# Graph attention layer followed by a top-two routed mixture of experts

A Trainium2 kernel in raw Bass, and a series of changes to it. Each change is traced through the code, then its result is given.

The kernel software-pipelines B batches through `iterations`, whose `body` runs 32 groups per trip on the tensor, scalar and vector engines: batch i is in attention, while i + 1 is prepared and batches i - 1 to i - 4 go through projection, normalisation, routing and record placement. The tensor engine accumulates into PSUM buffers such as `side_ps`, the scalar and vector engines evacuate them, the pool does additions and indirect scatters, and the sync and scalar queues move data between SBUF and DRAM scratch. `place_records` and `scatter_records` write token records to `rec_dram`, grouped by expert. After the batch loop a tile table is built, each expert tile is loaded and run through two matmul layers, and its rows are scattered to `y_dram`, from which the sync queue loads each token's two rows. All ordering between engines and transfers comes from counted semaphores such as `slot_dve`, `rec_in`, `rec_stored` and `rank_mm`.

## The inputs

The reference program's inputs, by name, type and shape:

~~~text
x: float32 [8, 1024, 128]
adj: int32 [1024, 1024]
L0_gnn_Wq: float32 [128, 128]
L0_gnn_bq: float32 [128]
L0_gnn_Wk: float32 [128, 128]
L0_gnn_bk: float32 [128]
L0_gnn_Wv: float32 [128, 128]
L0_gnn_bv: float32 [128]
L0_gnn_Wo: float32 [128, 128]
L0_gnn_bo: float32 [128]
L0_gnn_gamma: float32 [128]
L0_gnn_beta: float32 [128]
L0_ffn_Wg: float32 [128, 8]
L0_ffn_bg: float32 [8]
L0_ffn_bias: float32 [8]
L0_ffn_W1: float32 [8, 128, 256]
L0_ffn_b1: float32 [8, 256]
L0_ffn_W2: float32 [8, 256, 128]
L0_ffn_b2: float32 [8, 128]
~~~

## The kernel

This version passes the check below. Parts that the changes do not touch are left out, as marked.

~~~python
from contextlib import ExitStack
import numpy as np
import concourse.bass as bass
from concourse import mybir
F32 = mybir.dt.float32
F32R = mybir.dt.float32r
BF16 = mybir.dt.bfloat16
I32 = mybir.dt.int32
ALU = mybir.AluOpType
ACT = mybir.ActivationFunctionType
AX_X = mybir.AxisListType.X
P = 128
HEADS = 4
DH = P // HEADS
GROUPS = 32
LAG = 3
EPS = 1e-5
E_HI = float(np.exp(np.float32(10.0)))
E_LO = float(np.exp(np.float32(-10.0)))
FAR = 1.0e30
NO_EDGE = -float(2.0 ** 60)
ADDED = (0, 2, 4, 6)
BOUNDED = (1, 3, 5, 7)
STEPS = 19
TILE = 512
RANKS = 10
def at_least(eng, sem, value):
    if isinstance(value, int) and value <= 0:
        return
    eng.wait_ge(sem, value)
def gnn_moe_kernel(nc, x, adjT, WqT, WkT, WvT, WoT, bq, bk, bv, bo, gamma, beta,
                   Wg, bg, bias, W1, b1, W2, b2, out):
    B, N, F = x.shape[0], adjT.shape[0], WqT.shape[0]
    KT = N // P
    HALF = N // 2
    E = Wg.shape[1]
    HID = W1.shape[2]
    NH = HID // P
    T = B * N
    REC = F + 2 * E
    REGION = T + TILE
    TILES = 2 * T // TILE + E
    AREAS = 2 * E
    SCALE = float(1.0 / np.sqrt(np.float32(DH)))
    ctx = ExitStack()
    with ctx:
        def sb(name, shape, dt=F32):
            return ctx.enter_context(nc.sbuf_tensor(name, shape, dt))
        def ps(name, shape, dt=F32):
            return ctx.enter_context(nc.psum_tensor(name, shape, dt))
        def sem(name):
            return ctx.enter_context(nc.semaphore(name))
        xn_dram = nc.dram_tensor("xn_scratch", [B, P, KT * F], F32, kind="Internal").ap()
        x1_dram = nc.dram_tensor("x1_scratch", [B, P, KT * F], F32, kind="Internal").ap()
        x3_dram = nc.dram_tensor("x3_scratch", [B, P, KT * F], F32, kind="Internal").ap()
        rec_dram = nc.dram_tensor("rec_scratch", [E * REGION + E * TILE, REC], F32, kind="Internal").ap()
        y_dram = nc.dram_tensor("y_scratch", [2 * T + AREAS * TILE, F], F32, kind="Internal").ap()
        pick_dram = nc.dram_tensor("pick_scratch", [TILES, E], F32, kind="Internal").ap()
        q_dram, k_dram = (nc.dram_tensor(f"{n}_scratch", [4, DH, HEADS, N], F32, kind="Internal").ap() for n in "qk")
        den_dram = nc.dram_tensor("den_scratch", [HEADS, KT, HALF], F32, kind="Internal").ap()
        rden_dram = nc.dram_tensor("rden_scratch", [HEADS, KT, HALF], F32, kind="Internal").ap()
# ... lines 62 to 122 left out
        def part(*shape):
            size = int(np.prod(shape))
            at = taken[0]
            taken[0] += size
            assert taken[0] <= room.shape[1]
            v = room[:, at:at + size]
            return v if len(shape) == 1 else v.rearrange("p (a b) -> p a b", a=shape[0])
# ... lines 130 to 223 left out
        def back(k, u, n):
            return (k, u - n) if u >= n else (k - 1, u - n + 4)
        FILLS = 12 + KT
        TABLE = 10 + E
        block = ctx.enter_context(nc.Block())
        def iterations(eng, body, last=B - 2):
            def step(i):
                body(i, att=i < B, pre=i + 1 < B, first=1 <= i <= B, second=2 <= i <= B + 1,
                     third=3 <= i <= B + 2, fourth=i >= 4)
            for i in range(5):
                step(i)
            with eng.Fori(5, last + 1) as i:
                body(i, att=True, pre=True, first=True, second=True, third=True, fourth=True)
            for i in range(last + 1, B + 4):
                step(i)
        @block.sync
        def _(sp):
            def load_xpre(j):
                at_least(sp, xn_done, KT * j)
                sp.dma_start(xpre[:].rearrange("p t f -> p (t f)"),
                             x[bass.ds(j, 1)].rearrange("a p n -> p (a n)")).then_inc(xpre_in, 16)
            def store_parts(j, half, n):
                sp.wait_ge(pre_dve, 6 * j + 3 + 2 * n + half)
                cols = slice(half * HALF, (half + 1) * HALF)
                for row, src in enumerate(((q_hi, q_lo, q_hi, q_lo), (k_hi, k_hi, k_lo, k_lo))[n]):
                    sp.dma_start((q_dram, k_dram)[n][row, :, :, cols].rearrange("d h n -> h d n"),
                                 src[:, cols if n == 0 else slice(None)].bitcast(F32)).then_inc((q_stored, k_stored)[n][half], 16)
            def stack_q(j, half):
                sp.wait_ge(q_stored[half], 64 * j + 64)
                cols = slice(half * HALF, (half + 1) * HALF)
                sp.dma_start(qstack[:, :, cols].bitcast(F32),
                             q_dram[:, :, :, cols].rearrange("r d h n -> (r d) h n")).then_inc(q_in[half], 16)
            def stack_k(j, half):
                sp.wait_ge(k_stored[half], 64 * j + 64)
                cols = slice(half * HALF, (half + 1) * HALF)
                sp.dma_start(kstack[:, :, cols].bitcast(F32),
                             k_dram[:, :, :, cols].rearrange("r d h n -> (r d) h n")).then_inc(k_in[half], 16)
            def hand_v(j, half):
                at_least(sp, pv_done, GROUPS * (j - 1) + 24 + 8 * half)
                sp.dma_start(vfull[:, 4 * half:4 * half + 4, :], vnew[:, 4 * half:4 * half + 4, :]).then_inc(v_in[half], 16)
            def store_xn(j):
                sp.wait_ge(xn_done, KT * j + KT)
                sp.dma_start(xn_dram[bass.ds(j, 1)].rearrange("a p n -> p (a n)"),
                             xn[:].rearrange("p t f -> p (t f)")).then_inc(xn_stored, 16)
# ... lines 268 to 285 left out
            store_parts(0, 0, 1)
            store_parts(0, 1, 1)
            stack_k(0, 0)
            hand_v(0, 0)
            def body(i, att, pre, first, second, third, fourth):
                if att:
                    hand_v(i, 1)
                    stack_k(i, 1)
                    stack_q(i, 1)
                if first:
                    if second:
                        sp.wait_ge(o_done, 2 * (i - 2) + 2)
                    sp.wait_ge(xn_stored, 16 * (i - 1) + 16)
                    sp.dma_start(xnpost[:].rearrange("p t f -> p (t f)"),
                                 xn_dram[bass.ds(i - 1, 1)].rearrange("a p n -> p (a n)")).then_inc(post_in, 16)
                if pre:
                    store_xn(i + 1)
                    if not isinstance(i, int) or i + 2 < B:
                        load_xpre(i + 2)
# ... lines 305 to 307 left out
                if second:
                    sp.wait_ge(x1_done, 2 * (i - 2) + 2)
                    sp.dma_start(x1_dram[bass.ds(i - 2, 1)].rearrange("a p n -> p (a n)"),
                                 x1[:].rearrange("p t f -> p (t f)")).then_inc(x1_stored, 16)
                if first:
                    sp.dma_start(xpost[:].rearrange("p t f -> p (t f)"),
                                 x[bass.ds(i - 1, 1)].rearrange("a p n -> p (a n)")).then_inc(xpost_in, 16)
                if pre:
                    store_parts(i + 1, 0, 1)
                    stack_k(i + 1, 0)
                    hand_v(i + 1, 0)
                if second:
                    sp.wait_ge(x3_done, KT * (i - 2) + KT)
                    sp.dma_start(x3_dram[bass.ds(i - 2, 1)].rearrange("a p n -> p (a n)"),
                                 x3[:].rearrange("p t f -> p (t f)")).then_inc(x3_stored, 16)
                if pre:
                    store_parts(i + 1, 1, 1)
            iterations(sp, body, last=B - 3)
            sp.wait_ge(x1_stored, 16 * B)
            sp.wait_ge(idle_stored, 16 * E)
            sp.wait_ge(tail_made, 2)
            sp.wait_ge(table_dve, TABLE)
            for e in range(E):
                row = nc.values_load(tail_i[0:1, e:e + 1], engines=[mybir.EngineType.SP],
                                     min_val=e * REGION, max_val=e * REGION + T)
                sp.dma_start(rec_dram[bass.ds(row, TILE)].rearrange("(a p) r -> p a r", p=P), tail_fill
                             ).then_inc(tail_stored, 16)
            sp.dma_start(pick_dram.rearrange("(a t) e -> a (t e)", a=1),
                         pick.rearrange("p t e -> p (t e)")[0:1]).then_inc(pick_stored, 16)
            sp.wait_ge(tail_stored, 16 * E)
            sp.wait_ge(pick_stored, 16)
            sp.wait_ge(rec_stored, 32 * KT * B)
            def load_tile(k, u):
                t = 4 * k + u
                e = nc.values_load(expert_i[0:1, bass.ds(t, 1)], engines=[mybir.EngineType.SP], min_val=0, max_val=E - 1)
                row = nc.values_load(start_i[0:1, bass.ds(t, 1)], engines=[mybir.EngineType.SP],
                                     min_val=0, max_val=E * REGION + (E - 1) * TILE)
                at_least(sp, y_dve, 16 * k + 4 * u - 12)
                sp.dma_start(w1_t[u], W1[bass.ds(e, 1)].rearrange("a p n -> p (a n)")).then_inc(tile_in[u], 16)
                sp.dma_start(w2_t[u], W2[bass.ds(e, 1)].rearrange("a p n -> p (a n)")).then_inc(tile_in[u], 16)
                sp.dma_start(b1_t[u], b1[bass.ds(e, 1)].rearrange("a p n -> p (a n)")).then_inc(tile_in[u], 16)
                sp.dma_start(b2_t[u], b2[bass.ds(e, 1)].to_broadcast([P, F])).then_inc(tile_in[u], 16)
                sp.dma_start(pick2_t[u].rearrange("p (c e) -> p c e", e=E),
                             pick_dram[bass.ds(t, 1)].unsqueeze(1).to_broadcast([P, 2, E])).then_inc(tile_in[u], 16)
                sp.dma_start(rec_t[u], rec_dram[bass.ds(row, TILE)].rearrange("(a p) r -> p a r", p=P)).then_inc(tile_in[u], 16)
            for u in range(4):
                load_tile(0, u)
# ... lines 355 to 361 left out
            for u in range(4):
                sp.wait_ge(y_stored[u], 64 * (TILES // 4))
            for j in range(B):
                if j >= 4:
                    sp.wait_ge(out_stored[j % 4], 16 * (j // 4))
                for c, y in enumerate((y_1st[j % 4], y_2nd[j % 4])):
                    at = j * N + c * T
                    sp.dma_start(y.rearrange("p (t f) -> p t f", f=F),
                                 y_dram[at:at + N].rearrange("(t p) f -> p t f", p=P)).then_inc(sum_in[j % 4], 16)
        @block.tensor
        def _(pe):
# ... lines 373 to 420 left out
            def before_prepare(j, u):
                if u == 0:
                    at_least(pe, pre_dve, 6 * j)
                elif u <= 2:
                    pe.wait_ge(pre_act, 6 * j + u)
                else:
                    pe.wait_ge(pre_dve, 6 * j + u - 2)
            def project(j, half):
                pe.wait_ge(sum_done, 3 * (2 * j + half) + 3)
                for t in range(4):
                    tile = 4 * half + t
                    mm = pe.matmul(side_ps[:, t * P:(t + 1) * P], ctxn[:, tile * P:(tile + 1) * P], wo[:],
                                   start=True, stop=True)
                mm.then_inc(o_mm, 1)
            def turn_x3(j, half):
                pe.wait_ge(x3_done, KT * j + 4 * half + 4)
                for t in range(4):
                    mm = pe.transpose(side_ps[:, t * P:(t + 1) * P], x3[:, 4 * half + t, :], ident[:])
                mm.then_inc(g_mm, 1)
            def logits(j):
                pe.wait_ge(x3T_done, 2 * j + 2)
                for t in range(KT):
                    mm = pe.matmul(side_ps[:, t * E:(t + 1) * E], x3T[:, t * P:(t + 1) * P], wg_sb[:],
                                   start=True, stop=True)
                mm.then_inc(g_mm, 1)
            def ranks(j):
                pe.wait_ge(count_dve, RANKS * j + RANKS)
                pe.matmul(side_ps[:, KT * E:2 * KT * E], tri[:], chosen[:].rearrange("p t e -> p (t e)"),
                          start=True, stop=False)
                pe.matmul(side_ps[:, KT * E:2 * KT * E], ones[:], before[:, 0:KT, :].rearrange("p t e -> p (t e)"),
                          start=False, stop=True).then_inc(rank_mm, 1)
            pe.wait_ge(fills, FILLS)
            pe.wait_ge(wproj_in, 16 * 5)
# ... lines 454 to 456 left out
            pe.wait_ge(fill_dve, KT + len(BOUNDED) + 1)
            def body(i, att, pre, first, second, third, fourth):
                for g in range(GROUPS):
                    if att:
# ... lines 461 to 512 left out
                            before_prepare(i + 1, 7)
                        prepare(i + 1, 7)
                    if g == 31 and second:
                        if pre:
                            pe.wait_ge(pre_dve, 6 * (i + 1) + 6)
                        else:
                            pe.wait_ge(x3T_done, 2 * (i - 2) + 1)
                        turn_x3(i - 2, 1)
            iterations(pe, body)
            pe.wait_ge(slot_dve, 6 * B)
            pe.matmul(side_ps[:, 0:E], ones[:], before[:, KT, :], start=True, stop=True).then_inc(rank_mm, 1)
            def turn_records(k, u):
                pe.wait_ge(tile_in[u], 96 * k + 96)
                at_least(pe, xT_done, 4 * k + u)
                for a in range(4):
                    mm = pe.transpose(side_ps[:, a * P:(a + 1) * P], rec_t[u][:, a, 0:F], ident[:])
                mm.then_inc(xT_mm, 1)
            def hidden_units(k, u):
                t, s = 4 * k + u, u % 2
                pe.wait_ge(xT_done, t + 1)
                at_least(pe, hid_done, NH * (t - 1))
                for h in range(NH):
                    mm = pe.matmul(score_ps[:, s, h, :], w1_t[u][:, h * P:(h + 1) * P], xT_t[s], start=True, stop=True)
                mm.then_inc(hid_mm, 1)
            def tile_output(k, u):
                t, s = 4 * k + u, u % 2
                pe.wait_ge(hid_done, NH * (t + 1))
                at_least(pe, y_dve, 4 * (t - 1))
                for a in range(4):
                    for h in range(NH):
                        mm = pe.matmul(ctx_ps[:, s, a * F:(a + 1) * F], hidden[:, s, h, a * P:(a + 1) * P],
                                       w2_t[u][:, h * F:(h + 1) * F], start=(h == 0), stop=(h == NH - 1))
                mm.then_inc(y_mm, 1)
# ... lines 546 to 564 left out
        def _(act):
            def exponentials(i, g):
                G = GROUPS * i + g
                act.wait_ge(qk_done, G + 1)
                at_least(act, clip_done, G - 1)
                act.activation(exps[:, g % 2].rearrange("p h n -> p (h n)"),
                               score_ps[:, g % 2].rearrange("p h n -> p (h n)"), ACT.Exp,
                               scale=SCALE).then_inc(exp_done, 1)
            def copy_context(i, half, kt):
                act.wait_ge(pv_done, GROUPS * i + 16 * half + 2 * kt + 2)
                if kt % 2 == 0:
                    at_least(act, product_done, 8 * (i - 1) + 4 * half + kt // 2 + 1)
                act.activation(ctxu[:, KT * half + kt, :], ctx_ps[:, kt % 2, :], ACT.Copy).then_inc(ctx_out, 1)
            def copy_sums(i, half):
                U = 2 * i + half
                act.wait_ge(pv_done, 16 * (U + 1))
                at_least(act, den_stored, 64 * U)
                act.activation(den[:], den_ps[:], ACT.Copy).then_inc(den_out, 1)
            def store_sums(i, half):
                U = 2 * i + half
                act.wait_ge(den_out, U + 1)
                at_least(act, den_in, 16 * U)
                for h in range(HEADS):
                    row = 64 * (1 - h // 2) + DH * (h % 2)
                    act.dma_start(den_dram[h], den[row:row + KT, :]).then_inc(den_stored, 16)
            def load_sums(i, half):
                U = 2 * i + half
                act.wait_ge(den_stored, 64 * (U + 1))
                at_least(act, rden_done, U)
                act.dma_start(den_sq[:], den_dram.rearrange("h j (a n) -> (h j a) n", n=P)).then_inc(den_in, 16)
            def store_reciprocals(i, half):
                U = 2 * i + half
                act.wait_ge(rden_done, U + 1)
                at_least(act, rdenB_in, 16 * U)
                act.dma_start(rden_dram.rearrange("h j (a n) -> (h j a) n", n=P), rden_sq[:]).then_inc(rden_stored, 16)
            def spread_reciprocals(i, half):
                U = 2 * i + half
                if isinstance(U, int) and U == 0:
                    act.wait_ge(idle_stored, 16 * E)
                act.wait_ge(rden_stored, 16 * (U + 1))
                at_least(act, sum_done, 3 * U)
                act.dma_start(rdenB[:].rearrange("p j n -> p (j n)"),
                              rden_dram.rearrange("h j n -> h (j n)").unsqueeze(1).to_broadcast([HEADS, DH, KT * HALF])
                              ).then_inc(rdenB_in, 16)
            def normalise(n, j, src, dst, done, tiles):
                for t in tiles:
                    act.activation(dst[:, t, :], src[:, t, :], ACT.Identity, bias=shift[n][:, t:t + 1],
                                   scale=rstd[n][:, t:t + 1]).then_inc(done, 1)
            def first_norm(j, tiles):
                act.wait_ge(norm_ready[0], 4 * j + 4)
                at_least(act, pre_mm, 8 * (j - 1) + 2)
                at_least(act, xn_stored, 16 * j)
                normalise(0, j, xpre, xn, xn_done, tiles)
            def evacuate(j, u):
                act.wait_ge(pre_mm, 8 * j + u + 1)
                if u < 2:
                    act.activation(xnT[:, u * 512:(u + 1) * 512], side_ps[:], ACT.Copy).then_inc(pre_act, 1)
                else:
                    half, n = u % 2, u // 2 - 2
                    at_least(act, (q_in, k_in)[n][half], 16 * j)
                    if n == 1:
                        at_least(act, k_stored[1 - half], 64 * (j + half))
                    act.activation((q_hi[:, half * HALF:(half + 1) * HALF], k_hi[:])[n], side_ps[:], ACT.Identity,
                                   bias=(bq_c, bk_c)[n][:, 0:1]).then_inc(pre_act, 1)
            def copy_turned(j, half):
                act.wait_ge(g_mm, 3 * j + half + 1)
                act.activation(x3T[:, half * 512:(half + 1) * 512], side_ps[:], ACT.Copy).then_inc(x3T_done, 1)
            act.dma_start(wo[:], WoT).then_inc(consts_in, 16)
            act.dma_start(wg_sb[:], Wg).then_inc(consts_in, 16)
# ... lines 634 to 641 left out
            def body(i, att, pre, first, second, third, fourth):
                for g in range(GROUPS):
# ... lines 644 to 669 left out
                            store_reciprocals(i - 1, 1)
                        if g == 12:
                            spread_reciprocals(i - 1, 1)
                    if pre:
                        if g in (2, 3, 4, 5):
                            first_norm(i + 1, (2 * g - 4, 2 * g - 3))
                        if g in (6, 8, 14, 17, 23, 28):
                            evacuate(i + 1, {6: 0, 8: 1, 14: 4, 17: 5, 23: 6, 28: 7}[g])
                    if second:
                        if g in (9, 10):
                            act.wait_ge(norm_ready[1], 4 * (i - 2) + 4)
                            normalise(1, i - 2, attn, attn, ln2_done, range(4 * (g - 9), 4 * (g - 8)))
                        if g in (23, 24):
                            act.wait_ge(norm_ready[2], 4 * (i - 2) + 4)
                            at_least(act, g_mm, 3 * (i - 2))
                            at_least(act, x3_stored, 16 * (i - 2))
                            normalise(2, i - 2, x1, x3, x3_done, range(4 * (g - 23), 4 * (g - 22)))
                        if g == 26:
                            at_least(act, g_mm, 3 * (i - 2))
                            copy_turned(i - 2, 0)
                        if g == 31:
                            copy_turned(i - 2, 1)
                    if fourth and g == 5:
                        at_least(act, rec_stored, 32 * KT * (i - 4))
                        act.wait_ge(x3_stored, 16 * (i - 4) + 16)
                        act.dma_start(rec[:, :, 0:F], x3_dram[bass.ds(i - 4, 1)].rearrange("a p (t f) -> p (a t) f", f=F)
                                      ).then_inc(rec_in, 16)
                    if third and g == 17:
                        act.wait_ge(top_dve, STEPS * (i - 3) + 12)
                        act.activation(ed[:], dm[:], ACT.Exp).then_inc(ed_done, 1)
            iterations(act, body)
            def copy_turned_records(k, u):
                t = 4 * k + u
                act.wait_ge(xT_mm, t + 1)
                at_least(act, hid_mm, t - 1)
                act.activation(xT_t[u % 2], side_ps[:], ACT.Copy).then_inc(xT_done, 1)
            def relus(k, u):
                t, s = 4 * k + u, u % 2
                act.wait_ge(hid_mm, t + 1)
                at_least(act, y_mm, t - 1)
                for h in range(NH):
                    act.activation(hidden[:, s, h, :], score_ps[:, s, h, :], ACT.Relu,
                                   bias=b1_t[u][:, h:h + 1]).then_inc(hid_done, 1)
# ... lines 713 to 728 left out
        def _(dve):
            def clip(i, g):
                half, kt = g // 16, g % 16 // 2
                G = GROUPS * i + g
# ... lines 733 to 742 left out
            def statistics(n, j, src):
# ... lines 744 to 752 left out
                dve.wait_ge(stats[n], 4 * j + 2)
                dve.scalar_tensor_tensor(mdif2[n][:], mdif[n][:], 0.25, mdif[n][:], ALU.mult, ALU.mult).then_inc(stats[n], 1)
                dve.wait_ge(stats[n], 4 * j + 3)
                dve.scalar_tensor_tensor(var[n][:], vsum[n][:], 1.0 / F, mdif2[n][:], ALU.mult, ALU.add
                                         ).then_inc(stats[n], 1)
            def evacuate(j, u):
                if u < 4:
                    dve.wait_ge(pre_mm, 8 * j + u + 1)
                    at_least(dve, v_in[u - 2], 16 * j)
                    dve.tensor_tensor(vnew[:, 4 * (u - 2):4 * (u - 1), :],
                                      side_ps[:].rearrange("p (t f) -> p t f", t=4),
                                      bv_b[:].unsqueeze(1).to_broadcast([P, 4, F]), ALU.add).then_inc(pre_dve, 1)
                else:
                    half, n = u % 2, u // 2 - 2
                    cols = slice(half * HALF, (half + 1) * HALF)
                    dve.wait_ge(pre_act, 6 * j + u - 1)
                    dve.scalar_tensor_tensor((q_lo[:, cols], k_lo[:])[n], side_ps[:], (bq_c, bk_c)[n][:, 0:1],
                                             (q_hi[:, cols], k_hi[:])[n].bitcast(F32),
                                             ALU.add, ALU.subtract).then_inc(pre_dve, 1)
            def turn_over(j, half):
                U = 2 * j + half
                dve.wait_ge(den_in, 16 * (U + 1))
                at_least(dve, rden_stored, 16 * U)
                dve.reciprocal(rden_sq[:], den_sq[:]).then_inc(rden_done, 1)
            def divide_contexts(j, half, n):
                U = 2 * j + half
                if n == 0:
                    dve.wait_ge(rdenB_in, 16 * (U + 1))
                    dve.wait_ge(ctx_out, 8 * (U + 1))
                kts = slice(2 * n, 2 * n + 2)
                dve.tensor_tensor(rdenB[:, kts, :], ctxu[:, KT * half + 2 * n:KT * half + 2 * n + 2, :],
                                  rdenB[:, kts, :], ALU.mult).then_inc(product_done, 1)
            def residual(j, half):
                dve.wait_ge(o_mm, 2 * j + half + 1)
                dve.wait_ge(xnb_done, j + 1)
                at_least(dve, x1_done, 2 * j)
                dve.tensor_tensor(attn[:, 4 * half:4 * half + 4, :], side_ps[:].rearrange("p (t f) -> p t f", t=4),
                                  xnpost[:, 4 * half:4 * half + 4, :], ALU.add).then_inc(o_done, 1)
# ... lines 791 to 838 left out
            def count_tokens(j):
                dve.wait_ge(top_dve, STEPS * j + 13)
                at_least(dve, rank_mm, j)
                at_least(dve, count_dve, RANKS * j)
                dve.tensor_tensor(chosen[:], oh1[:], oh2[:], ALU.add).then_inc(count_dve, 1)
                dve.tensor_copy(before[:, 0, :], before[:, KT, :]).then_inc(count_dve, 1)
                for t in range(KT):
                    dve.wait_ge(count_dve, RANKS * j + 2 + t)
                    dve.tensor_tensor(before[:, t + 1, :], before[:, t, :], chosen[:, t, :], ALU.add).then_inc(count_dve, 1)
            def place_records(j):
                dve.wait_ge(rank_mm, j + 1)
                dve.wait_ge(top_dve, STEPS * j + STEPS)
                at_least(dve, slot_dve, 6 * j)
                at_least(dve, rec_stored, 32 * KT * j)
                dve.tensor_tensor(slot[:], side_ps[:, KT * E:2 * KT * E].rearrange("p (t e) -> p t e", e=E),
                                  region0[:].unsqueeze(1).to_broadcast([P, KT, E]), ALU.add)
                dve.tensor_copy(rec[:, :, F:F + E], comb[:])
                dve.scalar_tensor_tensor(rec[:, :, F + E:REC], oh2[:], float(T),
                                         token[:].unsqueeze(2).to_broadcast([P, KT, E]),
                                         ALU.mult, ALU.add).then_inc(slot_dve, 1)
                dve.wait_ge(slot_dve, 6 * j + 1)
                dve.tensor_scalar(token[:], token[:], float(N), None, ALU.add)
                dve.tensor_tensor(in1[:], slot[:], oh1[:], ALU.mult).then_inc(slot_dve, 1)
                dve.tensor_tensor(in2[:], slot[:], oh2[:], ALU.mult).then_inc(slot_dve, 1)
                dve.wait_ge(slot_dve, 6 * j + 3)
                dve.tensor_reduce(slot_f[:, 0, :], in1[:], AX_X, ALU.add).then_inc(slot_dve, 1)
                dve.tensor_reduce(slot_f[:, 1, :], in2[:], AX_X, ALU.add).then_inc(slot_dve, 1)
                dve.wait_ge(slot_dve, 6 * j + 5)
                dve.tensor_copy(slot_i[:], slot_f[:]).then_inc(slot_dve, 1)
            dve.wait_ge(xpre_in, 16)
            statistics(0, 0, xpre)
            for t in range(KT):
                dve.wait_ge(adj_in, 16 * KT)
                if t in ADDED:
                    dve.tensor_scalar(addmask[:, ADDED.index(t), :], adj_sb[:, t, :].bitcast(I32), 0.0, NO_EDGE,
                                      ALU.is_equal, ALU.mult).then_inc(fill_dve, 1)
                else:
                    dve.tensor_scalar(clipmask[:, BOUNDED.index(t), :], adj_sb[:, t, :].bitcast(I32), 0.0, E_HI,
                                      ALU.not_equal, ALU.mult).then_inc(fill_dve, 1)
            dve.wait_ge(fill_dve, KT)
            for m in range(len(BOUNDED)):
                dve.tensor_scalar(clipmask[:, m, :], clipmask[:, m, :], E_LO, None, ALU.max).then_inc(fill_dve, 1)
            dve.wait_ge(wproj_in, 16 * 5)
            dve.wait_ge(consts_in, 16 * 8)
# ... lines 883 to 888 left out
            def body(i, att, pre, first, second, third, fourth):
                for g in range(GROUPS):
# ... lines 891 to 895 left out
                        if g in (1, 3, 5, 7):
                            divide_contexts(i - 1, 0, g // 2)
                        if g == 7:
                            turn_over(i - 1, 1)
                        if g == 20:
                            residual(i - 1, 0)
                        if g in (16, 18, 20, 22):
                            divide_contexts(i - 1, 1, g // 2 - 8)
                    if fourth and g == 1:
                        place_records(i - 4)
                    if third:
                        if 1 <= g <= 13:
                            top_step(i - 3, g)
                        if g == 16:
                            count_tokens(i - 3)
                        if 18 <= g <= 23:
                            top_step(i - 3, g - 4)
                    if second:
                        if g == 3:
# ... lines 915 to 928 left out
            at = lambda v, n: v.unsqueeze(1).to_broadcast([P, n, E])
            dve.wait_ge(rank_mm, B + 1)
            dve.wait_ge(tail_made, 5)
            dve.wait_ge(product_done, 8 * B)
            dve.tensor_copy(total, side_ps[:, 0:E]).then_inc(table_dve, 1)
            dve.wait_ge(table_dve, 1)
            dve.tensor_tensor(tail_f, total, region0[:], ALU.add)
            dve.tensor_tensor(more, total.unsqueeze(2).to_broadcast([P, E, T // TILE]),
                              bounds.unsqueeze(1).to_broadcast([P, E, T // TILE]), ALU.is_gt).then_inc(table_dve, 1)
            dve.wait_ge(table_dve, 2)
            dve.tensor_copy(tail_i, tail_f)
# ... lines 940 to 947 left out
            dve.tensor_tensor(reached, index_t.unsqueeze(2).to_broadcast([P, TILES, E]), at(upto, TILES), ALU.is_ge)
            dve.tensor_scalar(beyond, index_t, upto[:, E - 1:E], None, ALU.subtract).then_inc(table_dve, 1)
            dve.wait_ge(table_dve, 4 + E)
            dve.tensor_tensor(weighed, reached, at(step_of, TILES), ALU.mult)
# ... lines 952 to 956 left out
            dve.tensor_reduce(start_f, weighed, AX_X, ALU.add)
            dve.tensor_scalar(expert_f, expert_f, float(E - 1), None, ALU.min).then_inc(table_dve, 1)
            dve.wait_ge(table_dve, 6 + E)
            dve.tensor_tensor(weighed, beyond.unsqueeze(2).to_broadcast([P, TILES, E]), at(index_e, TILES),
# ... lines 961 to 967 left out
            def finish_tile(k, u):
# ... lines 969 to 974 left out
                dve.tensor_tensor(y_t[u], ctx_ps[:, s, :].rearrange("p (a f) -> p a f", a=4),
                                  b2_t[u].unsqueeze(1).to_broadcast([P, 4, F]), ALU.add).then_inc(y_dve, 1)
                dve.wait_ge(y_dve, 4 * t + 2)
                dve.tensor_copy(row_t[u], wd_t[s][:, :, 1]).then_inc(y_dve, 1)
                for a in range(4):
                    ins = dve.tensor_scalar(y_t[u][:, a, :], y_t[u][:, a, :], wd_t[s][:, a, 0:1], None, ALU.mult)
# ... lines 981 to 993 left out
        def _(pool):
# ... lines 995 to 998 left out
            pool.iota(rank[:], pattern=[[-1, E]], base=E, channel_multiplier=0,
                      allow_small_or_imprecise_dtypes=True).then_inc(fills, 1)
            pool.memset(ones[:], 1.0).then_inc(fills, 1)
            pool.memset(before[:, KT, :], 0.0).then_inc(fills, 1)
            pool.iota(region0[:], pattern=[[REGION, E]], base=0, channel_multiplier=0,
                      allow_small_or_imprecise_dtypes=True).then_inc(fills, 1)
            pool.iota(token[:], pattern=[[P, KT]], base=0, channel_multiplier=1,
                      allow_small_or_imprecise_dtypes=True).then_inc(fills, 1)
            pool.wait_ge(fills, 9)
            pool.affine_select(out=tri[:], in_=ones[:], compare_op=ALU.is_gt, fill=0.0, base=0,
                               pattern=[[1, P]], channel_multiplier=-1).then_inc(fills, 1)
            pool.affine_select(out=ident[:], in_=ident[:], compare_op=ALU.not_equal, fill=1.0, base=0,
                               pattern=[[-1, P]], channel_multiplier=1).then_inc(fills, 1)
            for t in range(KT):
                pool.memset(onehot[:, t, t:t + 1], 1.0).then_inc(fills, 1)
            pool.wait_ge(fills, 11 + KT)
            pool.tensor_copy(ident16[:], ident[:]).then_inc(fills, 1)
            def fill(records, area, made):
                pool.memset(records, 0.0).then_inc(made, 1)
                pool.wait_ge(made, 1)
                pool.iota(records[:, :, F + E:REC], pattern=[[P, 4], [TILE, E]], base=2 * T + area * TILE,
                          channel_multiplier=1, allow_small_or_imprecise_dtypes=True).then_inc(made, 1)
            fill(idle_fill, E, idle_made)
            def scale_and_shift(n, j, used):
                pool.wait_ge(stats[n], 4 * j + 4)
                at_least(pool, used, KT * j)
                pool.tensor_tensor(veps[n][:], var[n][:], eps8[:], ALU.add).then_inc(norm_ready[n], 1)
                pool.wait_ge(norm_ready[n], 4 * j + 1)
                pool.tensor_tensor(rstd[n][:], veps[n][:], mhalf8[:], ALU.pow).then_inc(norm_ready[n], 1)
                pool.wait_ge(norm_ready[n], 4 * j + 2)
                pool.tensor_tensor(nm[n][:], mean2[n][:], rstd[n][:], ALU.mult).then_inc(norm_ready[n], 1)
                pool.wait_ge(norm_ready[n], 4 * j + 3)
                pool.tensor_tensor(shift[n][:], nm[n][:], mhalf8[:], ALU.mult).then_inc(norm_ready[n], 1)
            pool.wait_ge(fills, FILLS)
            scale_and_shift(0, 0, xn_done)
            scale_and_shift(0, 1, xn_done)
            pool.wait_ge(consts_in, 16 * 8)
            def sum_key_tiles(j, half):
                U = 2 * j + half
                pool.wait_ge(product_done, 4 * (U + 1))
                pool.tensor_tensor(rdenB[:, 0:4, :], rdenB[:, 0:4, :], rdenB[:, 4:8, :], ALU.add).then_inc(sum_done, 1)
                pool.wait_ge(sum_done, 3 * U + 1)
                pool.tensor_tensor(rdenB[:, 0:2, :], rdenB[:, 0:2, :], rdenB[:, 2:4, :], ALU.add).then_inc(sum_done, 1)
                pool.wait_ge(sum_done, 3 * U + 2)
                at_least(pool, o_mm, 2 * (j - 1) + half + 1)
                pool.tensor_tensor(ctxn[:, half * HALF:(half + 1) * HALF], rdenB[:, 0, :], rdenB[:, 1, :], ALU.add
                                   ).then_inc(sum_done, 1)
            def scatter_records(j, tiles):
                for t in tiles:
                    for n in range(2):
                        pool.indirect_dma_start(rec_dram, bass.IndirectOffsetOnAxis(ap=slot_i[:, n, t:t + 1], axis=0),
                                                rec[:, t, :], None
                                                ).then_inc(rec_stored, 16)
            def prepare_table():
                pool.wait_ge(product_done, 8 * B)
                pool.wait_ge(sum_done, 6 * B)
                fill(tail_fill, 0, tail_made)
                for v, step in ((index_t, 1), (index_e, 1), (bounds, TILE)):
                    pool.iota(v, pattern=[[step, v.shape[1]]], base=0, channel_multiplier=0,
                              allow_small_or_imprecise_dtypes=True).then_inc(tail_made, 1)
            def body(i, att, pre, first, second, third, fourth):
                wide = lambda v: v[:].unsqueeze(1).to_broadcast([P, KT, F])
                if isinstance(i, int) and i == B + 3:
                    prepare_table()
                if second:
                    scale_and_shift(1, i - 2, ln2_done)
                if first:
                    sum_key_tiles(i - 1, 0)
                if fourth:
                    pool.wait_ge(fills, FILLS)
                    pool.wait_ge(slot_dve, 6 * (i - 4) + 6)
                    pool.wait_ge(rec_in, 16 * (i - 4) + 16)
                    scatter_records(i - 4, (0, 1))
                if first:
                    pool.wait_ge(post_in, 16 * (i - 1) + 16)
                    pool.tensor_tensor(xnpost[:], xnpost[:], wide(bo_b), ALU.add).then_inc(xnb_done, 1)
                if second:
                    pool.wait_ge(ln2_done, KT * (i - 2) + KT)
                    pool.tensor_tensor(attn[:], attn[:], wide(gamma_b), ALU.mult).then_inc(x1_done, 1)
                    pool.wait_ge(x1_done, 2 * (i - 2) + 1)
                    pool.wait_ge(xpb_done, (i - 2) + 1)
                    at_least(pool, x3_done, KT * (i - 2))
                    at_least(pool, x1_stored, 16 * (i - 2))
                    pool.tensor_tensor(x1[:], attn[:], xpost[:], ALU.add).then_inc(x1_done, 1)
                if fourth:
                    scatter_records(i - 4, (2, 3))
                if second:
                    scale_and_shift(2, i - 2, x3_done)
                if first:
                    pool.wait_ge(xpost_in, 16 * (i - 1) + 16)
                    pool.tensor_tensor(xpost[:], xpost[:], wide(beta_b), ALU.add).then_inc(xpb_done, 1)
                    sum_key_tiles(i - 1, 1)
                if fourth:
                    scatter_records(i - 4, (4, 5, 6, 7))
                if pre and (not isinstance(i, int) or i + 2 < B):
                    scale_and_shift(0, i + 2, xn_done)
            iterations(pool, body, last=B - 3)
            def pick_weights(k, u):
                pool.wait_ge(tile_in[u], 96 * k + 96)
                pool.tensor_tensor(picked[u % 2], rec_t[u][:, :, F:REC],
                                   pick2_t[u].unsqueeze(1).to_broadcast([P, 4, 2 * E]), ALU.mult).then_inc(picked_done, 1)
            def scatter_outputs(k, last):
                for u in range(4):
                    pool.wait_ge(y_dve, 4 * (4 * k + u) + 4)
                    if u < 3:
                        pick_weights(k, u + 1)
                    elif not last:
                        pick_weights(k + 1, 0)
                    for a in range(4):
                        pool.indirect_dma_start(y_dram, bass.IndirectOffsetOnAxis(ap=row_t[u][:, a:a + 1], axis=0),
                                                y_t[u][:, a, :], None).then_inc(y_stored[u], 16)
            pick_weights(0, 0)
            with pool.Fori(0, TILES // 4 - 1) as k:
                scatter_outputs(k, False)
            scatter_outputs(TILES // 4 - 1, True)
_INS = ["x", "adjT", "WqT", "WkT", "WvT", "WoT", "bq", "bk", "bv", "bo", "gamma", "beta",
        "Wg", "bg", "bias", "W1", "b1", "W2", "b2"]
def kernel(x, adj, L0_gnn_Wq, L0_gnn_bq, L0_gnn_Wk, L0_gnn_bk, L0_gnn_Wv, L0_gnn_bv, L0_gnn_Wo, L0_gnn_bo,
           L0_gnn_gamma, L0_gnn_beta, L0_ffn_Wg, L0_ffn_bg, L0_ffn_bias, L0_ffn_W1, L0_ffn_b1, L0_ffn_W2, L0_ffn_b2):
    import concourse.bacc as bacc
    from concourse.bass_utils import run_bass_kernel_spmd
    B, N, F = x.shape
    E, _, HID = L0_ffn_W1.shape
    KT, NH = N // P, HID // P
# ... lines 1123 to 1137 left out
    args = [nc.dram_tensor(f"in_{n}", laid[n].shape, mybir.dt.from_np(laid[n].dtype), kind="ExternalInput").ap()
            for n in _INS]
    out = nc.dram_tensor("out_0", (B, P, KT * F), F32, kind="ExternalOutput").ap()
# ... lines 1141 to 1144 left out
~~~

## The check

Each version is built for the chip and then run in the instruction-level simulator with its race detector on. The run must end, and the outputs must be finite and agree with the reference within bounds. A version can fail by a data race (a PSUM bank conflict among them), a semaphore race, a deadlock, NaN or inf, wrong values, a read of memory that it has not written, or a refusal by the build. The simulator fills memory that was never written with NaN and refuses most reads of bytes that still belong to an earlier tile.

## Change 1, to the kernel above

This one passes the check and is taken as given; a later change starts from it.

~~~diff
--- before.py
+++ after.py
@@ -519,7 +519,7 @@
                             pe.wait_ge(x3T_done, 2 * (i - 2) + 1)
                         turn_x3(i - 2, 1)
             iterations(pe, body)
-            pe.wait_ge(slot_dve, 6 * B)
+            pe.wait_ge(slot_dve, 6 * (B - 1) + 1)
             pe.matmul(side_ps[:, 0:E], ones[:], before[:, KT, :], start=True, stop=True).then_inc(rank_mm, 1)
             def turn_records(k, u):
                 pe.wait_ge(tile_in[u], 96 * k + 96)
@@ -676,20 +676,20 @@
                         if g in (6, 8, 14, 17, 23, 28):
                             evacuate(i + 1, {6: 0, 8: 1, 14: 4, 17: 5, 23: 6, 28: 7}[g])
                     if second:
-                        if g in (9, 10):
+                        if 9 <= g <= 12:
                             act.wait_ge(norm_ready[1], 4 * (i - 2) + 4)
-                            normalise(1, i - 2, attn, attn, ln2_done, range(4 * (g - 9), 4 * (g - 8)))
-                        if g in (23, 24):
+                            normalise(1, i - 2, attn, attn, ln2_done, range(2 * (g - 9), 2 * (g - 8)))
+                        if 23 <= g <= 26:
                             act.wait_ge(norm_ready[2], 4 * (i - 2) + 4)
                             at_least(act, g_mm, 3 * (i - 2))
                             at_least(act, x3_stored, 16 * (i - 2))
-                            normalise(2, i - 2, x1, x3, x3_done, range(4 * (g - 23), 4 * (g - 22)))
+                            normalise(2, i - 2, x1, x3, x3_done, range(2 * (g - 23), 2 * (g - 22)))
                         if g == 26:
                             at_least(act, g_mm, 3 * (i - 2))
                             copy_turned(i - 2, 0)
                         if g == 31:
                             copy_turned(i - 2, 1)
-                    if fourth and g == 5:
+                    if fourth and g == 7:
                         at_least(act, rec_stored, 32 * KT * (i - 4))
                         act.wait_ge(x3_stored, 16 * (i - 4) + 16)
                         act.dma_start(rec[:, :, 0:F], x3_dram[bass.ds(i - 4, 1)].rearrange("a p (t f) -> p (a t) f", f=F)
@@ -845,22 +845,22 @@
                 for t in range(KT):
                     dve.wait_ge(count_dve, RANKS * j + 2 + t)
                     dve.tensor_tensor(before[:, t + 1, :], before[:, t, :], chosen[:, t, :], ALU.add).then_inc(count_dve, 1)
+            def slots_of(j):
+                dve.wait_ge(rank_mm, j + 1)
+                at_least(dve, slot_dve, 6 * j)
+                dve.tensor_tensor(slot[:], side_ps[:, KT * E:2 * KT * E].rearrange("p (t e) -> p t e", e=E),
+                                  region0[:].unsqueeze(1).to_broadcast([P, KT, E]), ALU.add).then_inc(slot_dve, 1)
             def place_records(j):
-                dve.wait_ge(rank_mm, j + 1)
                 dve.wait_ge(top_dve, STEPS * j + STEPS)
-                at_least(dve, slot_dve, 6 * j)
+                dve.wait_ge(slot_dve, 6 * j + 1)
                 at_least(dve, rec_stored, 32 * KT * j)
-                dve.tensor_tensor(slot[:], side_ps[:, KT * E:2 * KT * E].rearrange("p (t e) -> p t e", e=E),
-                                  region0[:].unsqueeze(1).to_broadcast([P, KT, E]), ALU.add)
                 dve.tensor_copy(rec[:, :, F:F + E], comb[:])
                 dve.scalar_tensor_tensor(rec[:, :, F + E:REC], oh2[:], float(T),
-                                         token[:].unsqueeze(2).to_broadcast([P, KT, E]),
-                                         ALU.mult, ALU.add).then_inc(slot_dve, 1)
-                dve.wait_ge(slot_dve, 6 * j + 1)
-                dve.tensor_scalar(token[:], token[:], float(N), None, ALU.add)
+                                         token[:].unsqueeze(2).to_broadcast([P, KT, E]), ALU.mult, ALU.add)
                 dve.tensor_tensor(in1[:], slot[:], oh1[:], ALU.mult).then_inc(slot_dve, 1)
                 dve.tensor_tensor(in2[:], slot[:], oh2[:], ALU.mult).then_inc(slot_dve, 1)
                 dve.wait_ge(slot_dve, 6 * j + 3)
+                dve.tensor_scalar(token[:], token[:], float(N), None, ALU.add)
                 dve.tensor_reduce(slot_f[:, 0, :], in1[:], AX_X, ALU.add).then_inc(slot_dve, 1)
                 dve.tensor_reduce(slot_f[:, 1, :], in2[:], AX_X, ALU.add).then_inc(slot_dve, 1)
                 dve.wait_ge(slot_dve, 6 * j + 5)
@@ -902,6 +902,8 @@
                         if g in (16, 18, 20, 22):
                             divide_contexts(i - 1, 1, g // 2 - 8)
                     if fourth and g == 1:
+                        slots_of(i - 4)
+                    if fourth and g == 5:
                         place_records(i - 4)
                     if third:
                         if 1 <= g <= 13:
~~~

## Change 2, on top of change 1

~~~diff
--- before.py
+++ after.py
@@ -519,7 +519,7 @@
                             pe.wait_ge(x3T_done, 2 * (i - 2) + 1)
                         turn_x3(i - 2, 1)
             iterations(pe, body)
-            pe.wait_ge(slot_dve, 6 * (B - 1) + 1)
+            pe.wait_ge(slot_dve, 6 * B)
             pe.matmul(side_ps[:, 0:E], ones[:], before[:, KT, :], start=True, stop=True).then_inc(rank_mm, 1)
             def turn_records(k, u):
                 pe.wait_ge(tile_in[u], 96 * k + 96)
~~~

The change raises the tensor engine's wait before the final matmul into side_ps from 6 * (B - 1) + 1 to 6 * B on slot_dve. Two things are to be checked: whether slots_of and place_records together give slot_dve exactly six increments per batch, and whether the last place_records can finish without anything that the tensor engine issues after this wait.

`slots_of(j)` carries one `.then_inc(slot_dve, 1)`, on the `tensor_tensor` that reads `side_ps`. `place_records(j)` carries five: the products into `in1` and `in2`, the two `tensor_reduce` calls into `slot_f`, and the copy into `slot_i`. `body` calls each function once per batch, so batch j takes `slot_dve` from 6j to 6j + 6. The inner waits for 6j + 1, 6j + 3 and 6j + 5 each follow the instructions that post them. B batches end at exactly 6 * B.

The last batch is placed at i = B + 3. Its `slots_of` waits for `rank_mm` at B, one count per `ranks(j)`; only B + 1, awaited after the vector loop, needs the final matmul. Its `place_records` waits for `rec_stored` at 32 * KT * (B - 1). The pool supplies that by scattering batches through B - 2, for which it needs `slot_dve` at 6 * (B - 1) and `rec_in` at 16 * (B - 1).

Nothing in that chain stands behind the tensor wait, so 6 * B is reached. That count lies past 6 * (B - 1) + 1, so the read of `side_ps` is finished as well.

Verdict: it passes the check.

Result: the version passed the check.

## Change 3, to the kernel above

This one passes the check and is taken as given; some later changes start from it.

~~~diff
--- before.py
+++ after.py
@@ -689,7 +689,7 @@
                             copy_turned(i - 2, 0)
                         if g == 31:
                             copy_turned(i - 2, 1)
-                    if fourth and g == 5:
+                    if fourth and g == 7:
                         at_least(act, rec_stored, 32 * KT * (i - 4))
                         act.wait_ge(x3_stored, 16 * (i - 4) + 16)
                         act.dma_start(rec[:, :, 0:F], x3_dram[bass.ds(i - 4, 1)].rearrange("a p (t f) -> p (a t) f", f=F)
@@ -845,22 +845,22 @@
                 for t in range(KT):
                     dve.wait_ge(count_dve, RANKS * j + 2 + t)
                     dve.tensor_tensor(before[:, t + 1, :], before[:, t, :], chosen[:, t, :], ALU.add).then_inc(count_dve, 1)
+            def slots_of(j):
+                dve.wait_ge(rank_mm, j + 1)
+                at_least(dve, slot_dve, 6 * j)
+                dve.tensor_tensor(slot[:], side_ps[:, KT * E:2 * KT * E].rearrange("p (t e) -> p t e", e=E),
+                                  region0[:].unsqueeze(1).to_broadcast([P, KT, E]), ALU.add).then_inc(slot_dve, 1)
             def place_records(j):
-                dve.wait_ge(rank_mm, j + 1)
                 dve.wait_ge(top_dve, STEPS * j + STEPS)
-                at_least(dve, slot_dve, 6 * j)
+                dve.wait_ge(slot_dve, 6 * j + 1)
                 at_least(dve, rec_stored, 32 * KT * j)
-                dve.tensor_tensor(slot[:], side_ps[:, KT * E:2 * KT * E].rearrange("p (t e) -> p t e", e=E),
-                                  region0[:].unsqueeze(1).to_broadcast([P, KT, E]), ALU.add)
                 dve.tensor_copy(rec[:, :, F:F + E], comb[:])
                 dve.scalar_tensor_tensor(rec[:, :, F + E:REC], oh2[:], float(T),
-                                         token[:].unsqueeze(2).to_broadcast([P, KT, E]),
-                                         ALU.mult, ALU.add).then_inc(slot_dve, 1)
-                dve.wait_ge(slot_dve, 6 * j + 1)
-                dve.tensor_scalar(token[:], token[:], float(N), None, ALU.add)
+                                         token[:].unsqueeze(2).to_broadcast([P, KT, E]), ALU.mult, ALU.add)
                 dve.tensor_tensor(in1[:], slot[:], oh1[:], ALU.mult).then_inc(slot_dve, 1)
                 dve.tensor_tensor(in2[:], slot[:], oh2[:], ALU.mult).then_inc(slot_dve, 1)
                 dve.wait_ge(slot_dve, 6 * j + 3)
+                dve.tensor_scalar(token[:], token[:], float(N), None, ALU.add)
                 dve.tensor_reduce(slot_f[:, 0, :], in1[:], AX_X, ALU.add).then_inc(slot_dve, 1)
                 dve.tensor_reduce(slot_f[:, 1, :], in2[:], AX_X, ALU.add).then_inc(slot_dve, 1)
                 dve.wait_ge(slot_dve, 6 * j + 5)
@@ -902,6 +902,8 @@
                         if g in (16, 18, 20, 22):
                             divide_contexts(i - 1, 1, g // 2 - 8)
                     if fourth and g == 1:
+                        slots_of(i - 4)
+                    if fourth and g == 5:
                         place_records(i - 4)
                     if third:
                         if 1 <= g <= 13:
~~~

## Change 4, on top of change 3

~~~diff
--- before.py
+++ after.py
@@ -292,6 +292,11 @@
                     hand_v(i, 1)
                     stack_k(i, 1)
                     stack_q(i, 1)
+                if fourth:
+                    at_least(sp, rec_stored, 32 * KT * (i - 4))
+                    sp.wait_ge(x3_stored, 16 * (i - 4) + 16)
+                    sp.dma_start(rec[:, :, 0:F], x3_dram[bass.ds(i - 4, 1)].rearrange("a p (t f) -> p (a t) f", f=F)
+                                 ).then_inc(rec_in, 16)
                 if first:
                     if second:
                         sp.wait_ge(o_done, 2 * (i - 2) + 2)
@@ -324,6 +329,7 @@
                     store_parts(i + 1, 1, 1)
             iterations(sp, body, last=B - 3)
             sp.wait_ge(x1_stored, 16 * B)
+            sp.wait_ge(rec_stored, 32 * KT * B)
             sp.wait_ge(idle_stored, 16 * E)
             sp.wait_ge(tail_made, 2)
             sp.wait_ge(table_dve, TABLE)
@@ -336,7 +342,6 @@
                          pick.rearrange("p t e -> p (t e)")[0:1]).then_inc(pick_stored, 16)
             sp.wait_ge(tail_stored, 16 * E)
             sp.wait_ge(pick_stored, 16)
-            sp.wait_ge(rec_stored, 32 * KT * B)
             def load_tile(k, u):
                 t = 4 * k + u
                 e = nc.values_load(expert_i[0:1, bass.ds(t, 1)], engines=[mybir.EngineType.SP], min_val=0, max_val=E - 1)
@@ -519,7 +524,7 @@
                             pe.wait_ge(x3T_done, 2 * (i - 2) + 1)
                         turn_x3(i - 2, 1)
             iterations(pe, body)
-            pe.wait_ge(slot_dve, 6 * B)
+            pe.wait_ge(slot_dve, 6 * (B - 1) + 1)
             pe.matmul(side_ps[:, 0:E], ones[:], before[:, KT, :], start=True, stop=True).then_inc(rank_mm, 1)
             def turn_records(k, u):
                 pe.wait_ge(tile_in[u], 96 * k + 96)
~~~

The change adds a load of rec[:, :, 0:F] to the sync queue, moves that queue's final rec_stored wait earlier, and lowers the tensor engine's last slot_dve wait. Two things are to be checked: whether all writes of rec[:, :, 0:F] for a batch have landed when the rec_in wait releases scatter_records, and whether the sync queue's rec_stored waits can be met without its later transfers.

The new sync block issues `sp.dma_start(rec[:, :, 0:F], x3_dram[...])` with `.then_inc(rec_in, 16)`. The scalar engine's `if fourth and g == 7:` block still issues the same transfer with its own `.then_inc(rec_in, 16)`. At i = 4 both `at_least` calls on `rec_stored` get the value 0 and return, and each side waits only for `x3_stored` at 16. Neither waits on `rec_in`. The Trainium skill, page "DMA: Bandwidth & Descriptors", gives a waited completion semaphore as the only order between transfers, so two unordered writes hit the same bytes of `rec` in batch 0.

The count is wrong too: `rec_in` rises by 32 per batch, while the pool waits for 16 * (i - 4) + 16. Batch 1's 32 is already met by batch 0's pair. Batch 0's 16, too, can be met with part of the pair still in flight.

The sync wait at 32 * KT * (i - 4) needs pool trip i - 1, whose `post_in` and `xpost_in` come from earlier sync transfers. The final one needs the last scatters, which wait on `slot_dve` and `rec_in`. These can be met, and the race on `rec` decides.

Verdict: it fails with a data race.

Result: the version failed with a data race.

~~~text
RaceCondition: Single-core race (core 0)
WRITE(rec) without proper synchronization with prior op WRITE(rec) that updates rec_in to 16, but this WRITE only waited on rec_in >= 0. Both are SDMA packets (numbered per (queue, engine) ring, over the whole run, in the order their producers registered them): prior is packets on HWDGE queue of SP (qSPDynamicHW) engines 0,1,2,3,4,5,6,7,8,9,10,11,12,13,14,15 (#152 on engine 0); current is packets on HWDGE queue of Activation (qActDynamicHW) engines 0,1,2,3,4,5,6,7,8,9,10,11,12,13,14,15 (#62 on engine 0): different DMA queues, and nothing but a waited semaphore orders packets across queues. Rem [cut]
[cut]
~~~

## Change 5, on top of change 3

~~~diff
--- before.py
+++ after.py
@@ -519,7 +519,7 @@
                             pe.wait_ge(x3T_done, 2 * (i - 2) + 1)
                         turn_x3(i - 2, 1)
             iterations(pe, body)
-            pe.wait_ge(slot_dve, 6 * B)
+            pe.wait_ge(slot_dve, 6 * (B - 1) + 1)
             pe.matmul(side_ps[:, 0:E], ones[:], before[:, KT, :], start=True, stop=True).then_inc(rank_mm, 1)
             def turn_records(k, u):
                 pe.wait_ge(tile_in[u], 96 * k + 96)
@@ -689,7 +689,7 @@
                             copy_turned(i - 2, 0)
                         if g == 31:
                             copy_turned(i - 2, 1)
-                    if fourth and g == 7:
+                    if fourth and g == 5:
                         at_least(act, rec_stored, 32 * KT * (i - 4))
                         act.wait_ge(x3_stored, 16 * (i - 4) + 16)
                         act.dma_start(rec[:, :, 0:F], x3_dram[bass.ds(i - 4, 1)].rearrange("a p (t f) -> p (a t) f", f=F)
~~~

The change lowers the tensor engine's slot_dve wait before the final matmul to 6 * (B - 1) + 1 and moves the rec load from g == 7 to g == 5. Two things are to be checked: whether slots_of has finished reading side_ps for the last batch before that matmul writes it, and whether the rec_stored and x3_stored waits at g == 5 can be met without later scalar-engine work.

After batch B - 2 `slot_dve` stands at 6 * (B - 1). The next increment sits on the `tensor_tensor` of `slots_of(B - 1)`, the instruction that reads `side_ps[:, KT * E:2 * KT * E]`. The five increments of `place_records(B - 1)` come after it, at `g == 5`. The count 6 * (B - 1) + 1 therefore means that this read has completed, and the matmul into `side_ps[:, 0:E]` follows it.

At `g == 5` of trip i the load waits for `rec_stored` at 32 * KT * (i - 4), which is 2 * KT scatters of 16 for each batch through i - 5. The pool sends batch i - 5 in trip i - 1. Its first scatter there needs `rec_in` at 16 * (i - 5) + 16, from the scalar load of trip i - 1. Its last tiles follow `sum_key_tiles(i - 2, 1)`, which needs `product_done` at 8 * (i - 1), posted by `divide_contexts` at g 22 of vector trip i - 1; the scalar engine spreads those reciprocals at `g == 12` of that trip.

`x3_stored` at 16 * (i - 4) + 16 comes from sync trip i - 2, after `normalise` at g 23 and 24. All the scalar work involved precedes the wait.

Verdict: it passes the check.

Result: the version passed the check.

## Change 6, to the kernel above

~~~diff
--- before.py
+++ after.py
@@ -1087,12 +1087,21 @@
                 if first:
                     pool.wait_ge(xpost_in, 16 * (i - 1) + 16)
                     pool.tensor_tensor(xpost[:], xpost[:], wide(beta_b), ALU.add).then_inc(xpb_done, 1)
+                if fourth:
+                    scatter_records(i - 4, (2, 3, 4, 5))
+                if first:
                     sum_key_tiles(i - 1, 1)
                 if fourth:
-                    scatter_records(i - 4, (4, 5, 6, 7))
+                    scatter_records(i - 4, (6, 7))
                 if pre and (not isinstance(i, int) or i + 2 < B):
                     scale_and_shift(0, i + 2, xn_done)
             iterations(pool, body, last=B - 3)
+            pool.wait_ge(product_done, 8 * B)
+            pool.wait_ge(sum_done, 6 * B)
+            fill(tail_fill, 0, tail_made)
+            for v, step in ((index_t, 1), (index_e, 1), (bounds, TILE)):
+                pool.iota(v, pattern=[[step, v.shape[1]]], base=0, channel_multiplier=0,
+                          allow_small_or_imprecise_dtypes=True).then_inc(tail_made, 1)
             def pick_weights(k, u):
                 pool.wait_ge(tile_in[u], 96 * k + 96)
                 pool.tensor_tensor(picked[u % 2], rec_t[u][:, :, F:REC],
@@ -1105,8 +1114,8 @@
                     elif not last:
                         pick_weights(k + 1, 0)
                     for a in range(4):
-                        pool.indirect_dma_start(y_dram, bass.IndirectOffsetOnAxis(ap=row_t[u][:, a:a + 1], axis=0),
-                                                y_t[u][:, a, :], None).then_inc(y_stored[u], 16)
+                        pool.indirect_dma_start(y_dram, bass.IndirectOffsetOnAxis(ap=row_t[u % 2][:, a:a + 1], axis=0),
+                                                y_t[u % 2][:, a, :], None).then_inc(y_stored[u % 2], 16)
             pick_weights(0, 0)
             with pool.Fori(0, TILES // 4 - 1) as k:
                 scatter_outputs(k, False)
~~~

The change regroups the later scatter_records calls, adds a tail_fill and iota block after the loop, and indexes row_t, y_t and y_stored by u % 2 in scatter_outputs. Two things are to be checked: whether scatter_records sends each tile once per batch as the rec_stored counts assume, and whether every y_t[u] is scattered and every y_stored[u] reaches the count waited for.

The pool `body` already has `scatter_records(i - 4, (2, 3))` after the `x1` addition, and the diff leaves it there. It adds `scatter_records(i - 4, (2, 3, 4, 5))` after the `xpost` addition and ends with (6, 7). With (0, 1) that is ten sends for eight tiles. Each send is two transfers of 16, so `rec_stored` gains 320 per batch against 32 * KT = 256.

At i = 4 the second send of tile 2 uses the same `slot_i[:, n, t:t + 1]` and so the same rows of `rec_dram`. Between the sends the pool waits on `stats[2]`, `x3_done`, `norm_ready[2]` and `xpost_in`, not on `rec_stored`. The Trainium skill, page "DMA: Bandwidth & Descriptors", says that one queue does not order two writes. The rewrite of `rec_dram` is a data race. The bytes agree, but the surplus count would release batch 1's writes to `rec` with 64 counts outstanding.

`u % 2` gives `y_stored[0]` and `y_stored[1]` 128 per k and the other two nothing from `scatter_outputs`, so `y_t[2]` and `y_t[3]` are never sent. That second fault lies after the batch loop, so the race comes first.

Verdict: it fails with a data race.

Result: the version failed with a data race.

~~~text
RaceCondition: Single-core race (core 0)
WRITE(rec_scratch) without proper synchronization with prior op WRITE(rec_scratch) that updates rec_stored to 80, but this WRITE only waited on rec_stored >= 0. Both are SDMA packets (numbered per (queue, engine) ring, over the whole run, in the order their producers registered them): prior is packet #4 on SWDGE queue 0 (qPoolDynamic) engine 0; current is packet #8 on SWDGE queue 0 (qPoolDynamic) engine 0: same ring (engine 0), but no packet from #4 up to (not including) #8 carries DMB or WB, and a bit on the later packet itself orders nothing before it. Remedy: DMB or WB on the earlier packet [cut]
[cut]
~~~

## Change 7, on top of change 5

~~~diff
--- before.py
+++ after.py
@@ -689,7 +689,7 @@
                             copy_turned(i - 2, 0)
                         if g == 31:
                             copy_turned(i - 2, 1)
-                    if fourth and g == 5:
+                    if fourth and g == 7:
                         at_least(act, rec_stored, 32 * KT * (i - 4))
                         act.wait_ge(x3_stored, 16 * (i - 4) + 16)
                         act.dma_start(rec[:, :, 0:F], x3_dram[bass.ds(i - 4, 1)].rearrange("a p (t f) -> p (a t) f", f=F)
@@ -857,10 +857,10 @@
                 dve.tensor_copy(rec[:, :, F:F + E], comb[:])
                 dve.scalar_tensor_tensor(rec[:, :, F + E:REC], oh2[:], float(T),
                                          token[:].unsqueeze(2).to_broadcast([P, KT, E]), ALU.mult, ALU.add)
+                dve.tensor_scalar(token[:], token[:], float(N), None, ALU.add)
                 dve.tensor_tensor(in1[:], slot[:], oh1[:], ALU.mult).then_inc(slot_dve, 1)
                 dve.tensor_tensor(in2[:], slot[:], oh2[:], ALU.mult).then_inc(slot_dve, 1)
                 dve.wait_ge(slot_dve, 6 * j + 3)
-                dve.tensor_scalar(token[:], token[:], float(N), None, ALU.add)
                 dve.tensor_reduce(slot_f[:, 0, :], in1[:], AX_X, ALU.add).then_inc(slot_dve, 1)
                 dve.tensor_reduce(slot_f[:, 1, :], in2[:], AX_X, ALU.add).then_inc(slot_dve, 1)
                 dve.wait_ge(slot_dve, 6 * j + 5)
~~~

The change moves the rec load back to g == 7 and places the token update directly after the scalar_tensor_tensor that reads token, ahead of the in1 and in2 products. Two things are to be checked: whether the update of token is ordered after that read without a wait between them, and whether the load at g == 7 can complete without pool work that waits on rec_in.

The `scalar_tensor_tensor` into `rec[:, :, F + E:REC]` reads `token` through a broadcast view and carries no `.then_inc`. The line after it is now `dve.tensor_scalar(token[:], token[:], float(N), None, ALU.add)`, which overwrites all of `token`. The waits ahead of both are `top_dve`, `slot_dve` at 6 * j + 1 and `rec_stored`; 6 * j + 1 is posted by `slots_of`, before the read is issued. The next `slot_dve` increment is on the `in1` product, behind the update, and the wait for 6 * j + 3 comes later still.

So no count tells the update that the read has finished. The Trainium skill, page "VectorE: DVE Perf Modes", calls the DRAIN between vector ops a start-to-start gap and not a data-visibility fence, so queue position does not replace a wait. The write of `token` races with the read of `token`.

At `g == 7` the load needs `rec_stored` at 32 * KT * (i - 4), batches through i - 5. The pool sent those in trips through i - 1 on `rec_in` counts up to 16 * (i - 5) + 16, from earlier loads. That place holds, but the race remains.

Verdict: it fails with a data race.

Result: the version failed with a data race.

~~~text
RaceCondition: Single-core race (core 0)
WRITE(token) without proper synchronization with prior op READ(token) which is DVE instruction #396, but this WRITE is only synchronized with DVE instructions through #391.
Prior Instruction I-6895 : DVE TensorScalarPtr out=[dt.float32@rec_set+136:[[1152, 128], [144, 8], [1, 8]]] in=[dt.float32@oh2_set:[[64, 128], [1, 64]], 8192, dt.float32@token_set:[[8, 128], [1, 8], [0, 8]]] op0=AluOpType.mult reverse0=False op1=AluOpType.add reverse1=False apply_transpose=False is_tensor_scalar_addr=False is_scalar_tensor_tensor=True is_tensor_tensor_scan=False negate_second_output=False 
[cut]
~~~
